# Graph-network layer with residual layernorm: completion waits between the Pool set-up instructions of the prep phase, reviewed with the edge and node phases they feed

A Trainium2 kernel in raw Bass, reviewed for correctness before it was run.

## The reference

~~~python
import numpy as np
import jax
import jax.numpy as jnp
def _softmax(x, axis=-1):
    return jax.nn.softmax(x, axis=axis)
def _gelu(x):
    return jax.nn.gelu(x, approximate=True)
def _silu(x):
    return jax.nn.silu(x)
def _sigmoid(x):
    return jax.nn.sigmoid(x)
def _layernorm(x, axis=-1, eps=1e-05):
    m = jnp.mean(x, axis=axis, keepdims=True)
    v = jnp.var(x, axis=axis, keepdims=True)
    return (x - m) / jnp.sqrt(v + eps)
def _scatter_add(tgt, idx, src, axis=0):
    return tgt.at[idx].add(src)
def _segment_sum(src, seg, n):
    return jax.ops.segment_sum(src, seg, n)
kernel_name = 'mk_gnn_resnorm_d1_gnn_r8_9dfea2'
def setup_inputs(seed: int=0):
    np.random.seed(seed)
    _w = jnp.asarray
    def _rec_inputs():
        import jax
        import jax.numpy as jnp
        _gk = jax.random.key(seed)
        x = -0.0004287 + 1 * jax.random.normal(jax.random.fold_in(_gk, 1), (12500, 160), jnp.float32)
        src = jax.random.randint(jax.random.fold_in(_gk, 2), (400000,), 0, 12500, jnp.int32)
        dst = jnp.minimum((12500 * jax.random.uniform(jax.random.fold_in(_gk, 3), (400000,)) ** 2.0).astype(jnp.int32), 99999)
        _o = jnp.argsort(dst, stable=True)
        src = src[_o]
        dst = dst[_o]
        edge_attr_10 = jax.random.uniform(jax.random.fold_in(_gk, 12), (400000, 10), jnp.float32, 0.0, 1)
        edge_attr_4 = 0.000486536 + 0.999406 * jax.random.normal(jax.random.fold_in(_gk, 13), (400000, 4), jnp.float32)
        node_vec1 = -0.00786984 + 0.999612 * jax.random.normal(jax.random.fold_in(_gk, 14), (12500, 1), jnp.float32)
        node_vec1_n2 = -0.00786984 + 0.999612 * jax.random.normal(jax.random.fold_in(_gk, 15), (12500, 1), jnp.float32)
        node_vec1_n3 = -0.00786984 + 0.999612 * jax.random.normal(jax.random.fold_in(_gk, 16), (12500, 1), jnp.float32)
        return (x, src, dst, edge_attr_10, edge_attr_4, node_vec1, node_vec1_n2, node_vec1_n3)
    x, src, dst, edge_attr_10, edge_attr_4, node_vec1, node_vec1_n2, node_vec1_n3 = _rec_inputs()
    def _L0_gnn_setup():
        import jax, jax.numpy as jnp
        import numpy as np
        N = 3125
        E = 50000
        S = 64
        V = 32
        NB = 10
        H = 100
        WN = 192
        MID = 96
        NUM_NEIGHBORS = 16.0
        C_S = float(np.sin(np.pi / 8.0))
        C_X = float(np.cos(np.pi / 8.0))
        SQRT3 = float(np.sqrt(3.0))
        def fctp_scalar_attr(xs, xv, attr, Ws, Wv):
            s = xs * attr @ Ws
            v = jnp.einsum('nuc,uo->noc', xv * attr[:, :, None], Wv)
            return (s, v)
        key = jax.random.key(seed)
        k = jax.random.split(key, 24)
        def w(i, shape):
            return jax.random.normal(k[i], shape, jnp.float32) / np.sqrt(float(shape[0]))
        return {'node_input': jax.random.normal(k[0], (N, S + 3 * V), jnp.float32), 'node_attr': jax.random.normal(k[1], (N, 1), jnp.float32), 'node_crystal_attr': jax.random.normal(k[2], (N, 1), jnp.float32), 'sym_mask': jax.random.normal(k[3], (N, 1), jnp.float32), 'edge_attr': jax.random.normal(k[4], (E, 4), jnp.float32), 'edge_length_embedded': jax.random.uniform(k[5], (E, NB), dtype=jnp.float32), 'edge_src': jax.random.randint(k[6], (E,), 0, N), 'edge_dst': jax.random.randint(k[7], (E,), 0, N), 'Ws_sc_a': w(8, (S, S)), 'Wv_sc_a': w(9, (V, V)), 'Ws_sc_c': w(10, (S, S)), 'Wv_sc_c': w(11, (V, V)), 'Ws_l1_a': w(12, (S, S)), 'Wv_l1_a': w(13, (V, V)), 'Ws_l1_c': w(14, (S, S)), 'Wv_l1_c': w(15, (V, V)), 'W_fc1': w(16, (NB, H)), 'W_fc2': w(17, (H, WN)), 'Ws_l2_a': w(18, (MID, MID)), 'Wv_l2_a': w(19, (MID, MID)), 'Ws_l2_c': w(20, (MID, MID)), 'Wv_l2_c': w(21, (MID, MID)), 'Ws_l3': w(22, (MID, S)), 'Wv_l3': w(23, (MID, V))}
    _L0_gnn_all = _L0_gnn_setup()
    _L0_gnn_in = {k: v for k, v in _L0_gnn_all.items() if k in ('Ws_sc_a', 'Wv_sc_a', 'Ws_sc_c', 'Wv_sc_c', 'Ws_l1_a', 'Wv_l1_a', 'Ws_l1_c', 'Wv_l1_c', 'W_fc1', 'W_fc2', 'Ws_l2_a', 'Wv_l2_a', 'Ws_l2_c', 'Wv_l2_c', 'Ws_l3', 'Wv_l3')}
    del _L0_gnn_all
    return {'x': x, 'src': src, 'dst': dst, 'edge_attr_10': edge_attr_10, 'edge_attr_4': edge_attr_4, 'node_vec1': node_vec1, 'node_vec1_n2': node_vec1_n2, 'node_vec1_n3': node_vec1_n3, 'L0_gnn_Ws_sc_a': _L0_gnn_in['Ws_sc_a'], 'L0_gnn_Wv_sc_a': _L0_gnn_in['Wv_sc_a'], 'L0_gnn_Ws_sc_c': _L0_gnn_in['Ws_sc_c'], 'L0_gnn_Wv_sc_c': _L0_gnn_in['Wv_sc_c'], 'L0_gnn_Ws_l1_a': _L0_gnn_in['Ws_l1_a'], 'L0_gnn_Wv_l1_a': _L0_gnn_in['Wv_l1_a'], 'L0_gnn_Ws_l1_c': _L0_gnn_in['Ws_l1_c'], 'L0_gnn_Wv_l1_c': _L0_gnn_in['Wv_l1_c'], 'L0_gnn_W_fc1': _L0_gnn_in['W_fc1'], 'L0_gnn_W_fc2': _L0_gnn_in['W_fc2'], 'L0_gnn_Ws_l2_a': _L0_gnn_in['Ws_l2_a'], 'L0_gnn_Wv_l2_a': _L0_gnn_in['Wv_l2_a'], 'L0_gnn_Ws_l2_c': _L0_gnn_in['Ws_l2_c'], 'L0_gnn_Wv_l2_c': _L0_gnn_in['Wv_l2_c'], 'L0_gnn_Ws_l3': _L0_gnn_in['Ws_l3'], 'L0_gnn_Wv_l3': _L0_gnn_in['Wv_l3']}
def reference(x, src, dst, edge_attr_10, edge_attr_4, node_vec1, node_vec1_n2, node_vec1_n3, L0_gnn_Ws_sc_a, L0_gnn_Wv_sc_a, L0_gnn_Ws_sc_c, L0_gnn_Wv_sc_c, L0_gnn_Ws_l1_a, L0_gnn_Wv_l1_a, L0_gnn_Ws_l1_c, L0_gnn_Wv_l1_c, L0_gnn_W_fc1, L0_gnn_W_fc2, L0_gnn_Ws_l2_a, L0_gnn_Wv_l2_a, L0_gnn_Ws_l2_c, L0_gnn_Wv_l2_c, L0_gnn_Ws_l3, L0_gnn_Wv_l3):
    import jax
    import jax.numpy as jnp
    def _L0_gnn_ref(node_input, node_attr, node_crystal_attr, sym_mask, edge_attr, edge_length_embedded, edge_src, edge_dst, Ws_sc_a, Wv_sc_a, Ws_sc_c, Wv_sc_c, Ws_l1_a, Wv_l1_a, Ws_l1_c, Wv_l1_c, W_fc1, W_fc2, Ws_l2_a, Wv_l2_a, Ws_l2_c, Wv_l2_c, Ws_l3, Wv_l3):
        import jax, jax.numpy as jnp
        import numpy as np
        N = 3125
        E = 50000
        S = 64
        V = 32
        NB = 10
        H = 100
        WN = 192
        MID = 96
        NUM_NEIGHBORS = 16.0
        C_S = float(np.sin(np.pi / 8.0))
        C_X = float(np.cos(np.pi / 8.0))
        SQRT3 = float(np.sqrt(3.0))
        def fctp_scalar_attr(xs, xv, attr, Ws, Wv):
            s = xs * attr @ Ws
            v = jnp.einsum('nuc,uo->noc', xv * attr[:, :, None], Wv)
            return (s, v)
        n = node_input.shape[0]
        xs = node_input[:, :S]
        xv = node_input[:, S:].reshape(n, V, 3)
        ssa, sva = fctp_scalar_attr(xs, xv, node_attr, Ws_sc_a, Wv_sc_a)
        ssc, svc = fctp_scalar_attr(xs, xv, node_crystal_attr, Ws_sc_c, Wv_sc_c)
        s_s, s_v = (ssa + ssc, sva + svc)
        l1a_s, l1a_v = fctp_scalar_attr(xs, xv, node_attr, Ws_l1_a, Wv_l1_a)
        l1c_s, l1c_v = fctp_scalar_attr(xs, xv, node_crystal_attr, Ws_l1_c, Wv_l1_c)
        x1s, x1v = (l1a_s + l1c_s, l1a_v + l1c_v)
        weight = jax.nn.silu(edge_length_embedded @ W_fc1) @ W_fc2
        w0 = weight[:, :S]
        w1 = weight[:, S:2 * S]
        w2 = weight[:, 2 * S:2 * S + V]
        w3 = weight[:, 2 * S + V:]
        gs = x1s[edge_src]
        gv = x1v[edge_src]
        e_s = edge_attr[:, :1]
        e_v = edge_attr[:, 1:]
        mid0a = w0 * gs * e_s
        mid0b = w3 * (jnp.einsum('euc,ec->eu', gv, e_v) / SQRT3)
        mid1a = w1[:, :, None] * gs[:, :, None] * e_v[:, None, :]
        mid1b = w2[:, :, None] * gv * e_s[:, :, None]
        edge_feat = jnp.concatenate([mid0a, mid0b, mid1a.reshape(-1, 3 * S), mid1b.reshape(-1, 3 * V)], axis=-1)
        agg = jax.ops.segment_sum(edge_feat, edge_dst, num_segments=n) / np.sqrt(NUM_NEIGHBORS)
        m_s = agg[:, :MID]
        m_v = agg[:, MID:].reshape(n, MID, 3)
        l2a_s, l2a_v = fctp_scalar_attr(m_s, m_v, node_attr, Ws_l2_a, Wv_l2_a)
        l2c_s, l2c_v = fctp_scalar_attr(m_s, m_v, node_crystal_attr, Ws_l2_c, Wv_l2_c)
        m_s, m_v = (l2a_s + l2c_s, l2a_v + l2c_v)
        o_s, o_v = fctp_scalar_attr(m_s, m_v, sym_mask, Ws_l3, Wv_l3)
        out_s = C_S * s_s + C_X * o_s
        out_v = C_S * s_v + C_X * o_v
        return jnp.concatenate([out_s, out_v.reshape(n, 3 * V)], axis=-1)
    x = _layernorm(x + _L0_gnn_ref(x, node_vec1, node_vec1_n2, node_vec1_n3, edge_attr_4, edge_attr_10, src, dst, L0_gnn_Ws_sc_a, L0_gnn_Wv_sc_a, L0_gnn_Ws_sc_c, L0_gnn_Wv_sc_c, L0_gnn_Ws_l1_a, L0_gnn_Wv_l1_a, L0_gnn_Ws_l1_c, L0_gnn_Wv_l1_c, L0_gnn_W_fc1, L0_gnn_W_fc2, L0_gnn_Ws_l2_a, L0_gnn_Wv_l2_a, L0_gnn_Ws_l2_c, L0_gnn_Wv_l2_c, L0_gnn_Ws_l3, L0_gnn_Wv_l3), axis=-1)
    return x
_drawn_inputs = setup_inputs
def setup_inputs(seed=0):
    import zlib
    import numpy as np
    out = dict(_drawn_inputs(seed))
    spreads = {}
    factors = {}
    for name, (base, spread) in spreads.items():
        noise = np.random.default_rng([zlib.crc32(name.encode()), seed]).standard_normal(out[name].shape)
        drawn = base * np.exp(spread * noise) if base else spread * noise
        out[name] = jnp.asarray(drawn.astype(out[name].dtype))
    for name, factor in factors.items():
        out[name] = (out[name] * factor).astype(out[name].dtype)
    return out
~~~

## The kernel before

This version failed with a data race:

~~~text
RaceCondition: Serialization hazard (Pool instruction with Q7 core 0 writing SBUF partitions 64-79 then Pool instruction with Q7 core 4 writing SBUF partitions 64-79): the earlier instruction is Pool instruction #6 and engine Pool is only synchronized with Pool instructions through #4 when the current instruction issues; two Q7 cores both reading, or both writing, the same 16 SBUF partitions at the same time can corrupt data and hang the Pool engine (seen on trn2 hardware). Make the Pool engine wait for the earlier instruction's completion before it issues the current one.
Earlier instruction:
I-305 :  PL Memset out=[dt.float32@rowscale_set+64:[[1, 32], [1, 1]]] mode=Const constant=1058262330  update:S[scale_set]++1
Current instruction:
I-306 :  PL Iota out=[dt.float32@iota32_set:[[32, 128], [1, 32]]] pattern=[[1, 32]] base=0 channel_multiplier=0 
~~~

~~~python
from contextlib import ExitStack
import concourse.bass as bass
from concourse import mybir
F32, I32 = mybir.dt.float32, mybir.dt.int32
ALU, ACT, AX = mybir.AluOpType, mybir.ActivationFunctionType, mybir.AxisListType
N, E, S, V, NB, H = 12500, 400000, 64, 32, 10, 100
MID = S + V
D = S + 3 * V
VS = 3 * V
P = 128
NT = -(-N // P)
NP = NT * P
CH = 7
NCH = NT // CH
TILES = E // P
GT = (3, 2)
SUB = sum(GT)
NSUB = 5
ST = SUB * NSUB
NSB = TILES // ST
NG = 2 * NSUB
WIN = 32
SLOTS = NP // WIN
C_S, C_X = 0.3826834323650898, 0.9238795325112867
NEIGHBORS = 16.0
EPS = 1e-5
def prep_phase(nc, q, keep):
    with ExitStack() as ctx:
        sb = lambda name, shape, dt=F32: ctx.enter_context(nc.sbuf_tensor(name, shape, dt))
        sem = lambda name: ctx.enter_context(nc.semaphore(name))
        xTa = [sb(f"xTa{b}", [P, CH * P]) for b in range(2)]
        xTb = [sb(f"xTb{b}", [V, CH * P]) for b in range(2)]
        attrs = [sb(f"attrs{b}", [P, CH, 3]) for b in range(2)]
        wl1a = sb("wl1a", [P, 2 * D])
        wl1b = sb("wl1b", [V, 2 * S])
        part = [sb(f"part{b}", [P, D]) for b in range(2)]
        x1 = [sb(f"x1_{b}", [P, CH, D]) for b in range(2)]
        dst = sb("dst_rows_sb", [NSB, ST * P], I32)
        first, last = sb("first", [NSB, NG]), sb("last", [NSB, NG])
        firsti, sloti = sb("firsti", [NSB, NG], I32), sb("sloti", [NSB, NG], I32)
        span, spani = sb("span", [NSB, NG]), sb("spani", [NSB, NG], I32)
        slotf = sb("slotf", [NSB, NG])
        ftab, itab = sb("ftab_sb", [NSB, 2 * NG]), sb("itab_sb", [NSB, 2 * NG], I32)
        l2T = sb("l2T_sb", [MID, 4 * MID])
        l3 = sb("l3_sb", [MID, S + V])
        rowscale = sb("rowscale", [MID, 1])
        node_ps = [ctx.enter_context(nc.psum_tensor(f"node_ps{b}", [P, 512], F32)) for b in range(2)]
        w3_ps = ctx.enter_context(nc.psum_tensor("w3_ps", [MID, 512], F32))
        weights_in = sem("weights_in")
        x_in = [sem(f"x_in{b}") for b in range(2)]
        dst_in, l_in, chain = sem("dst_in"), sem("l_in"), sem("chain")
        node_mm = sem("node_mm")
        part_done = sem("part_done")
        x1_done = sem("x1_done")
        x1_free = sem("x1_free")
        x1_out = sem("x1_out")
        w3_mm, tab_done, tab_out, scale_set = sem("w3_mm"), sem("tab_done"), sem("tab_out"), sem("scale_set")
        block = ctx.enter_context(nc.Block())
        @block.sync
        def _(sp):
            def load(c, b):
                sp.dma_start(xTa[b][:], q["xT"][0:P, bass.ds(c * (CH * P), CH * P)]).then_inc(x_in[b], 16)
                sp.dma_start(xTb[b][:], q["xT"][P:D, bass.ds(c * (CH * P), CH * P)]).then_inc(x_in[b], 16)
                sp.dma_start(attrs[b][:], q["attrs"][:, bass.ds(c * CH, CH), :]).then_inc(x_in[b], 16)
            sp.dma_start(wl1a[:], q["wl1a"]).then_inc(weights_in, 16)
            sp.dma_start(wl1b[:], q["wl1b"]).then_inc(weights_in, 16)
            for b in range(2):
                load(b, b)
            with sp.Fori(0, NCH // 2 - 1) as i:
                for b in range(2):
                    sp.wait_ge(x1_done, (2 * i + b + 1) * CH + 2)
                    load(2 * i + b + 2, b)
        @block.scalar
        def _(act):
            act.dma_start(dst[:], q["dst_rows"]).then_inc(dst_in, 16)
            for to, of in ((l2T, "l2T"), (l3, "l3"), (keep["wsca"], "wsca"), (keep["wscb"], "wscb"),
                           (keep["iden"], "iden")):
                act.dma_start(to[:], q[of]).then_inc(l_in, 16)
            with act.Fori(0, NCH // 2) as i:
                for u in range(2 * CH):
                    b, t = u // CH, u % CH
                    n = i * (2 * CH) + u
                    act.wait_ge(node_mm, n + 1)
                    act.wait_ge(x1_done, n + 1)
                    nc.scalar.activation(part[u % 2][:], node_ps[u % 2][:, 0:D], ACT.Copy,
                                         scale=attrs[b][:, t, 0:1]).then_inc(part_done, 1)
            act.wait_ge(l_in, 80)
            act.wait_ge(tab_done, 1)
            act.dma_start(q["ftab"], ftab[:]).then_inc(tab_out, 16)
            act.dma_start(q["itab"], itab[:]).then_inc(tab_out, 16)
            act.wait_ge(tab_out, 32)
        @block.tensor
        def _(pe):
            pe.wait_ge(weights_in, 32)
            with pe.Fori(0, NCH // 2) as i:
                for u in range(2 * CH):
                    b, t = u // CH, u % CH
                    n = i * (2 * CH) + u
                    if t == 0:
                        pe.wait_ge(x_in[b], i * 48 + 48)
                    pe.wait_ge(x1_done, n + 1)
                    ps = node_ps[u % 2][:, 0:2 * D]
                    nc.tensor.matmul(ps, xTa[b][:, t * P:(t + 1) * P], wl1a[:], start=True, stop=False,
                                     skip_group_check=True)
                    nc.tensor.matmul(ps.rearrange("p (k d) -> p k d", k=2)[:, :, VS:D],
                                     xTb[b][:, t * P:(t + 1) * P], wl1b[:], start=False, stop=True,
                                     skip_group_check=True).then_inc(node_mm, 1)
            pe.wait_ge(l_in, 80)
            for k in range(2):
                nc.tensor.matmul(w3_ps[:, k * S:(k + 1) * S], l2T[:, k * MID:(k + 1) * MID], l3[:, 0:S],
                                 start=True, stop=True)
            for k in range(2):
                mm = nc.tensor.matmul(w3_ps[:, 2 * S + k * V:2 * S + (k + 1) * V],
                                      l2T[:, (2 + k) * MID:(3 + k) * MID], l3[:, S:], start=True, stop=True)
            mm.then_inc(w3_mm, 1)
        @block.gpsimd
        def _(pool):
            nc.gpsimd.memset(rowscale[0:S, :], 1.0).then_inc(scale_set, 1)
            nc.gpsimd.memset(rowscale[S:MID, :], float(3.0 ** -0.5)).then_inc(scale_set, 1)
            nc.gpsimd.iota(keep["iota32"][:], pattern=[[1, WIN]], base=0, channel_multiplier=0,
                           allow_small_or_imprecise_dtypes=True)
            for blk in range(P // WIN):
                nc.gpsimd.iota(keep["iota_row"][blk * WIN:(blk + 1) * WIN, :], pattern=[[1, 1]], base=0,
                               channel_multiplier=1, allow_small_or_imprecise_dtypes=True)
            nc.gpsimd.memset(keep["agg"][:], 0.0)
            with pool.Fori(0, NCH // 2) as i:
                for b in range(2):
                    pool.wait_ge(x1_done, (2 * i + b + 1) * CH + 2)
                    pool.dma_start(q["x1_rows"][:, bass.ds((2 * i + b) * CH, CH), :], x1[b][:]).then_inc(x1_out, 16)
                    pool.wait_ge(x1_out, (2 * i + b + 1) * 16)
                    nc.gpsimd.sem_inc(x1_free, 1)
        @block.vector
        def _(dve):
            links = [0]
            def link(ins):
                links[0] += 1
                ins.then_inc(chain, 1)
                dve.wait_ge(chain, links[0])
            nc.vector.sem_inc(x1_done, 2)
            nc.vector.sem_inc(x1_free, 2)
            with dve.Fori(0, NCH // 2) as i:
                for u in range(2 * CH):
                    b, t = u // CH, u % CH
                    n = i * (2 * CH) + u
                    dve.wait_ge(part_done, n + 1)
                    if t == 0:
                        dve.wait_ge(x1_free, 2 * i + b + 1)
                    nc.vector.scalar_tensor_tensor(
                        x1[b][:, t, :], node_ps[u % 2][:, D:2 * D], attrs[b][:, t, 1:2], part[u % 2][:],
                        ALU.mult, ALU.add).then_inc(x1_done, 1)
            dve.wait_ge(dst_in, 16)
            nodes = dst[:].rearrange("p (s e) -> p s e", s=NSUB)
            for to, op in ((first, ALU.min), (last, ALU.max)):
                kinds = to[:].rearrange("p (s k) -> p s k", k=2)
                nc.vector.tensor_reduce(kinds[:, :, 0:1], nodes[:, :, 0:GT[0] * P], AX.X, op)
                link(nc.vector.tensor_reduce(kinds[:, :, 1:2], nodes[:, :, GT[0] * P:], AX.X, op))
            for to in (first, last):
                link(nc.vector.tensor_scalar(to[:], to[:], 0.0, float(N - 1), ALU.max, ALU.min))
            nc.vector.tensor_copy(firsti[:], first[:])
            link(nc.vector.tensor_tensor(span[:], last[:], first[:], ALU.subtract))
            link(nc.vector.tensor_copy(spani[:], span[:]))
            link(nc.vector.tensor_single_scalar(sloti[:], firsti[:], 5, ALU.arith_shift_right))
            nc.vector.tensor_single_scalar(itab[:, NG:], spani[:], 5, ALU.arith_shift_right)
            link(nc.vector.tensor_copy(slotf[:], sloti[:]))
            nc.vector.tensor_copy(ftab[:, 0:NG], first[:])
            nc.vector.tensor_scalar(ftab[:, NG:], slotf[:], float(WIN), None, ALU.mult)
            nc.vector.tensor_scalar(itab[:, 0:NG], slotf[:], float(MID), None, ALU.mult).then_inc(tab_done, 1)
            dve.wait_ge(w3_mm, 1)
            dve.wait_ge(scale_set, 2)
            nc.vector.tensor_scalar(keep["w3s"][:], w3_ps[:, 0:2 * S], rowscale[:], None, ALU.mult)
            nc.vector.tensor_copy(keep["w3v"][:], w3_ps[:, 2 * S:2 * S + 2 * V])
def edge_phase(nc, q, keep):
    with ExitStack() as ctx:
        sb = lambda name, shape, dt=F32: ctx.enter_context(nc.sbuf_tensor(name, shape, dt))
        ps = lambda name, cols: ctx.enter_context(nc.psum_tensor(name, [P, cols], F32))
        sem = lambda name: ctx.enter_context(nc.semaphore(name))
        agg = keep["agg"]
        w1 = sb("w1", [P, NSUB * H])
        w2 = sb("w2", [H, 2 * MID])
        swap = sb("swap", [P, 3 * P])
        src = [sb(f"src{b}", [P, ST], I32) for b in range(2)]
        dsti = [sb(f"dsti{b}", [P, ST], I32) for b in range(2)]
        ea = [sb(f"ea{b}", [P, ST, 4]) for b in range(2)]
        tab = [sb(f"tab{b}", [P, 2 * NG]) for b in range(2)]
        regs_row = [sb(f"regs_row{b}", [1, 2 * NG], I32) for b in range(2)]
        elen = [sb(f"elen{b}", [P, SUB * P]) for b in range(2)]
        gat = sb("gat", [P, ST, D])
        hid = [sb(f"hid{k}", [H, GT[k] * P]) for k in range(2)]
        feat = [sb(f"feat{k}", [P, GT[k], 2, D]) for k in range(2)]
        hot = [sb(f"hot{k}", [P, GT[k], WIN]) for k in range(2)]
        sel = [sb(f"sel{k}", [P, GT[k], 4, WIN]) for k in range(2)]
        dstf = sb("dstf", [P, ST])
        rel = [sb(f"rel{b}", [P, ST]) for b in range(2)]
        off = [sb(f"off{b}", [P, ST]) for b in range(2)]
        wrap, beyond = sb("wrap", [P, ST]), sb("beyond", [P, ST])
        row = [sb(f"row{b}", [P, ST]) for b in range(2)]
        m = sb("m", [P, NG])
        keep_lo = [sb(f"keep_lo{b}", [P, NG]) for b in range(2)]
        keep_hi = [sb(f"keep_hi{b}", [P, NG]) for b in range(2)]
        stage = [sb(f"stage{k}", [P, VS]) for k in range(2)]
        xrel, xoff, xrow, xa = sb("xrel", [P, GT[0]]), sb("xoff", [P, GT[0]]), sb("xrow", [P, GT[0]]), sb("xa", [P, GT[0]])
        xhot = sb("xhot", [P, GT[0], WIN])
        xsel = sb("xsel", [P, GT[0], 4, WIN])
        xstage = sb("xstage", [P, VS])
        hid_ps = [ps(f"hid_ps{k}", 512) for k in range(2)]
        wgt_ps = [ps("wgt_ps0", 1024), ps("wgt_ps1", 512)]
        win_ps = [ps(f"win_ps{k}", 512) for k in range(2)]
        xwin_ps = ps("xwin_ps", 512)
        const_in, w1_zero = sem("const_in"), sem("w1_zero")
        src_in = [sem(f"src_in{b}") for b in range(2)]
        edge_in = [sem(f"edge_in{b}") for b in range(2)]
        row_in = [sem(f"row_in{b}") for b in range(2)]
        len_in = [sem(f"len_in{b}") for b in range(2)]
        gat_in = [sem(f"gat_in{j}") for j in range(NG)]
        hid_mm = sem("hid_mm")
        silu_done = sem("silu_done")
        wgt_mm = sem("wgt_mm")
        feat_done = sem("feat_done")
        sel_done = sem("sel_done")
        win_mm = sem("win_mm")
        stage_done = sem("stage_done")
        swap_mm = sem("swap_mm")
        agg_done = sem("agg_done")
        slots_seen = sem("slots_seen")
        hot_done, prep, rows_done = sem("hot_done"), sem("prep"), sem("rows_done")
        x_ready, x_win, x_stage, x_swap, x_chain = (sem(n) for n in ("x_ready", "x_win", "x_stage", "x_swap", "x_chain"))
        block = ctx.enter_context(nc.Block())
        def tile0(j):
            return (j // 2) * SUB + (j % 2) * GT[0]
        @block.sync
        def _(sp):
            def load(n, b):
                row0 = bass.ds(n, 1)
                sp.dma_start(src[b][:], q["src_cols"][row0].rearrange("a p t -> p (a t)")).then_inc(src_in[b], 16)
                sp.dma_start(dsti[b][:], q["dst_cols"][row0].rearrange("a p t -> p (a t)")).then_inc(edge_in[b], 16)
                sp.dma_start(ea[b][:].rearrange("p t c -> p (t c)"),
                             q["ea"][row0].rearrange("a p t -> p (a t)")).then_inc(edge_in[b], 16)
                sp.dma_start(tab[b][:], q["ftab"][row0, :].to_broadcast([P, 2 * NG])).then_inc(edge_in[b], 16)
                sp.dma_start(regs_row[b][:], q["itab"][row0, :]).then_inc(row_in[b], 16)
                sp.dma_start(elen[b][0:NSUB * NB, :],
                             q["elen"][row0].rearrange("a p e -> p (a e)")).then_inc(len_in[b], 16)
            sp.dma_start(w2[:], q["w2"]).then_inc(const_in, 16)
            sp.dma_start(swap[:], q["swap"]).then_inc(const_in, 16)
            sp.wait_ge(w1_zero, 3)
            for s in range(NSUB):
                sp.dma_start(w1[s * NB:(s + 1) * NB, s * H:(s + 1) * H], q["w1"]).then_inc(const_in, 16)
            for b in range(2):
                load(b, b)
            with sp.Fori(0, (NSB - 3) // 2) as i:
                for b in range(2):
                    sp.wait_ge(agg_done, (2 * i + b + 1) * NG + 2)
                    load(2 * i + b + 2, b)
            sp.wait_ge(agg_done, (NSB - 2) * NG + 2)
            load(NSB - 1, 0)
        def superblocks(eng, body):
            with eng.Fori(0, NSB // 2) as i:
                for b in range(2):
                    body(2 * i + b, i, b, False)
            body(NSB - 1, NSB // 2, 0, True)
        @block.gpsimd
        def _(pool):
            nc.gpsimd.memset(w1[:], 0.0).then_inc(w1_zero, 1)
            for b in range(2):
                nc.gpsimd.memset(elen[b][:], 0.0).then_inc(w1_zero, 1)
            def body(n, i, b, last):
                pool.wait_ge(src_in[b], i * 16 + 16)
                for j in range(NG):
                    pool.wait_ge(feat_done, n * NG + j + 1)
                    nc.gpsimd.sem_inc(slots_seen, 1)
                    for t in range(tile0(j), tile0(j) + GT[j % 2]):
                        nc.gpsimd.indirect_dma_start(
                            out=gat[:, t, :], out_offset=None, in_=q["x1"],
                            in_offset=bass.IndirectOffsetOnAxis(ap=src[b][:, t:t + 1], axis=0)
                        ).then_inc(gat_in[j], 16)
            superblocks(pool, body)
        @block.scalar
        def _(act):
            nc.scalar.sem_inc(silu_done, 2)
            def silu(g, k):
                act.wait_ge(hid_mm, g + 1)
                act.wait_ge(wgt_mm, g + 1)
                nc.scalar.activation(hid[k][:], hid_ps[k][0:H, 0:GT[k] * P], ACT.Silu).then_inc(silu_done, 1)
            def body(n, i, b, last):
                for j in range(NG):
                    g, k = n * NG + j, j % 2
                    if not (last and j + 3 >= NG):
                        silu(g + 3, (j + 3) % 2)
                    act.wait_ge(win_mm, g + 3)
                    act.wait_ge(swap_mm, g + 1)
                    nc.scalar.activation(stage[k][:], win_ps[k][:, 0:VS], ACT.Copy).then_inc(stage_done, 1)
            for g in range(3):
                silu(g, g % 2)
            superblocks(act, body)
        @block.tensor
        def _(pe):
            nc.tensor.sem_inc(wgt_mm, 2)
            nc.tensor.sem_inc(win_mm, 2)
            nc.tensor.sem_inc(swap_mm, 2)
            extra_reg = pe.alloc_register("pe_extra")
            count = pe.alloc_register("pe_count")
            pe.reg_mov(count, 0)
            pe.wait_ge(const_in, 16 * (2 + NSUB))
            def hidden(g, j, b, i):
                k = j % 2
                if j == 0:
                    pe.wait_ge(len_in[b], i * 16 + 16)
                pe.wait_ge(silu_done, g + 1)
                nc.tensor.matmul(hid_ps[k][0:H, 0:GT[k] * P], w1[:, (j // 2) * H:(j // 2 + 1) * H],
                                 elen_of(b, j), start=True, stop=True).then_inc(hid_mm, 1)
            def elen_of(b, j):
                c0 = (j % 2) * GT[0] * P
                return elen[b][:, c0:c0 + GT[j % 2] * P]
            def weights(g, k):
                pe.wait_ge(silu_done, g + 3)
                pe.wait_ge(feat_done, g + NG - 1)
                for t in range(GT[k]):
                    mm = nc.tensor.matmul(wgt_ps[k][:, t * 256:t * 256 + 2 * MID], hid[k][:, t * P:(t + 1) * P],
                                          w2[:], start=True, stop=True)
                mm.then_inc(wgt_mm, 1)
            def window(to, one_hot, k):
                for t in range(GT[k]):
                    for c in range(4):
                        mm = nc.tensor.matmul(to[c * WIN:(c + 1) * WIN, 0:D], one_hot[:, t, c, :],
                                              feat[k][:, t, min(c, 1), :], start=t == 0, stop=t == GT[k] - 1,
                                              tile_position=(0, c * WIN))
                return mm
            def swapped(to, of):
                for c in range(3):
                    mm = nc.tensor.matmul(to[:, D:D + V], swap[:, c * P:(c + 1) * P], of[:, c * V:(c + 1) * V],
                                          start=c == 0, stop=c == 2)
                return mm
            for g in range(2):
                hidden(g, g, 0, 0)
            weights(0, 0)
            hidden(2, 2, 0, 0)
            weights(1, 1)
            def body(n, i, b, last):
                pe.wait_ge(row_in[b], i * 16 + 16)
                for j in range(NG):
                    g, k = n * NG + j, j % 2
                    pe.wait_ge(feat_done, g + NG + 1)
                    pe.wait_ge(sel_done, g + 1)
                    pe.wait_ge(agg_done, g + 1)
                    window(win_ps[k], sel[k], k).then_inc(win_mm, 1)
                    if not (last and j + 2 >= NG):
                        weights(g + 2, k)
                    if not (last and j + 3 >= NG):
                        j3 = (j + 3) % NG
                        over = j + 3 >= NG
                        hidden(g + 3, j3, (b + 1) % 2 if over else b, (i + b if over else i))
                    pe.wait_ge(stage_done, g + 1)
                    swapped(win_ps[k], stage[k]).then_inc(swap_mm, 1)
                    pe.reg_load(extra_reg, regs_row[b][0:1, NG + j:NG + j + 1])
                    extra = pe.snap(extra_reg, min_val=0, max_val=SLOTS)
                    with pe.If(extra > 0):
                        with pe.Fori(0, extra) as _w:
                            pe.reg_add(count, count, 1)
                            pe.wait_ge(x_ready, pe.snap(count))
                            window(xwin_ps, xsel, k).then_inc(x_win, 1)
                            pe.wait_ge(x_stage, pe.snap(count))
                            swapped(xwin_ps, xstage).then_inc(x_swap, 1)
            superblocks(pe, body)
        @block.vector
        def _(dve):
            nc.vector.sem_inc(feat_done, NG)
            nc.vector.sem_inc(agg_done, 2)
            slot_reg, extra_reg = dve.alloc_register("dve_slot"), dve.alloc_register("dve_extra")
            count = dve.alloc_register("dve_count")
            dve.reg_mov(count, 0)
            PREP = 4
            def kinds(ap):
                v = ap.rearrange("p (s t) -> p s t", t=SUB)
                return v[:, :, 0:GT[0]], v[:, :, GT[0]:]
            def rows(n, i, b):
                dve.wait_ge(edge_in[b], i * 48 + 48)
                first = tab[b][:, 0:NG].rearrange("p (s k) -> p s k", k=2)
                slot0 = tab[b][:, NG:].rearrange("p (s k) -> p s k", k=2)
                nc.vector.tensor_copy(dstf[:], dsti[b][:])
                nc.vector.tensor_tensor(m[:], tab[b][:, 0:NG], tab[b][:, NG:], ALU.subtract).then_inc(prep, 1)
                dve.wait_ge(prep, n * PREP + 1)
                for k in range(2):
                    shape = [P, NSUB, GT[k]]
                    nc.vector.tensor_tensor(kinds(rel[b][:])[k], kinds(dstf[:])[k],
                                            first[:, :, k:k + 1].to_broadcast(shape), ALU.subtract)
                    nc.vector.tensor_tensor(kinds(off[b][:])[k], kinds(dstf[:])[k],
                                            slot0[:, :, k:k + 1].to_broadcast(shape), ALU.subtract)
                nc.vector.tensor_scalar(keep_lo[b][:], m[:], keep["iota_row"][:], None, ALU.is_le)
                nc.vector.tensor_scalar(keep_hi[b][:], m[:], keep["iota_row"][:], None, ALU.is_gt).then_inc(prep, 1)
                dve.wait_ge(prep, n * PREP + 2)
                nc.vector.tensor_scalar(wrap[:], off[b][:], float(WIN), -float(WIN), ALU.is_ge, ALU.mult)
                nc.vector.tensor_scalar(beyond[:], rel[b][:], float(WIN), 1000.0, ALU.is_ge, ALU.mult).then_inc(prep, 1)
                dve.wait_ge(prep, n * PREP + 3)
                nc.vector.tensor_tensor(wrap[:], wrap[:], beyond[:], ALU.add).then_inc(prep, 1)
                dve.wait_ge(prep, n * PREP + 4)
                nc.vector.tensor_tensor(row[b][:], off[b][:], wrap[:], ALU.add).then_inc(rows_done, 1)
                dve.wait_ge(rows_done, n + 1)
            def one_hot(to, rows_of, k):
                shape = [P, GT[k], WIN]
                return nc.vector.tensor_tensor(to[:, 0:GT[k], :], keep["iota32"][:, None, :].to_broadcast(shape),
                                               rows_of[:, :, None].to_broadcast(shape), ALU.is_equal)
            def scaled(to, hots, b, t0, k):
                shape = [P, GT[k], 4, WIN]
                return nc.vector.tensor_tensor(to[:, 0:GT[k]], hots[:, 0:GT[k], None, :].to_broadcast(shape),
                                               ea[b][:, t0:t0 + GT[k], :, None].to_broadcast(shape), ALU.mult)
            def block_of(g, n, i, b, j):
                k, t0 = j % 2, tile0(j)
                if j == 0:
                    rows(n, i, b)
                dve.wait_ge(win_mm, g + 1)
                one_hot(hot[k], row[b][:, t0:t0 + GT[k]], k).then_inc(hot_done, 1)
                dve.wait_ge(wgt_mm, g + 3)
                dve.wait_ge(gat_in[j], n * (16 * GT[k]) + 16 * GT[k])
                T = GT[k]
                w = wgt_ps[k][:].rearrange("p (t c) -> p t c", c=256)[:, 0:T, :]
                rows_g = gat[:, t0:t0 + T, :]
                nc.vector.tensor_tensor(
                    feat[k][:, :, :, VS:D], w[:, :, 0:2 * S].rearrange("p t (h s) -> p t h s", h=2),
                    rows_g[:, :, None, VS:D].to_broadcast([P, T, 2, S]), ALU.mult)
                for h in range(2):
                    f = nc.vector.tensor_tensor(
                        feat[k][:, :, h, 0:VS].rearrange("p t (c u) -> p t c u", c=3),
                        w[:, :, None, 2 * S + h * V:2 * S + (h + 1) * V].to_broadcast([P, T, 3, V]),
                        rows_g[:, :, 0:VS].rearrange("p t (c u) -> p t c u", c=3), ALU.mult)
                f.then_inc(feat_done, 1)
                dve.wait_ge(hot_done, g + 1)
                scaled(sel[k], hot[k], b, t0, k).then_inc(sel_done, 1)
            def add_window(win, col, b, j):
                for half, mask in ((0, keep_lo), (1, keep_hi)):
                    to = agg[:, bass.ds(col + half * MID, MID)]
                    last = nc.vector.scalar_tensor_tensor(to, win[:, VS:D + V], mask[b][:, j:j + 1], to,
                                                          ALU.mult, ALU.add)
                return last
            def more_windows(b, j, extra):
                k, t0 = j % 2, tile0(j)
                T = GT[k]
                tiles = slice(t0, t0 + T)
                with dve.If(extra > 0):
                    nc.vector.tensor_copy(xrel[:, 0:T], rel[b][:, tiles])
                    nc.vector.tensor_copy(xoff[:, 0:T], off[b][:, tiles])
                    nc.vector.drain()
                    with dve.Fori(0, extra) as _w:
                        dve.reg_add(count, count, 1)
                        dve.reg_add(slot_reg, slot_reg, MID)
                        for a in (xrel, xoff):
                            nc.vector.tensor_scalar(a[:, 0:T], a[:, 0:T], -float(WIN), None, ALU.add)
                        nc.vector.drain()
                        for of, lim, op, val in ((xoff, float(WIN), ALU.is_ge, -float(WIN)),
                                                 (xrel, float(WIN), ALU.is_ge, 1000.0),
                                                 (xrel, 0.0, ALU.is_lt, 1000.0)):
                            nc.vector.tensor_scalar(xa[:, 0:T], of[:, 0:T], lim, val, op, ALU.mult)
                            nc.vector.drain()
                            nc.vector.tensor_tensor(xrow[:, 0:T], xoff[:, 0:T] if of is xoff else xrow[:, 0:T],
                                                    xa[:, 0:T], ALU.add)
                            nc.vector.drain()
                        one_hot(xhot, xrow[:, 0:T], k)
                        nc.vector.drain()
                        scaled(xsel, xhot, b, t0, k).then_inc(x_ready, 1)
                        dve.wait_ge(x_win, dve.snap(count))
                        nc.vector.tensor_copy(xstage[:], xwin_ps[:, 0:VS]).then_inc(x_stage, 1)
                        dve.wait_ge(x_swap, dve.snap(count))
                        add_window(xwin_ps, dve.snap(slot_reg, min_val=0, max_val=(SLOTS - 2) * MID), b, j)
                        nc.vector.drain()
            def body(n, i, b, last):
                dve.wait_ge(row_in[b], i * 16 + 16)
                for j in range(NG):
                    g = n * NG + j
                    if not (last and j + 1 >= NG):
                        if j + 1 < NG:
                            block_of(g + 1, n, i, b, j + 1)
                        else:
                            block_of(g + 1, n + 1, i + b, (b + 1) % 2, 0)
                    dve.reg_load(slot_reg, regs_row[b][0:1, j:j + 1])
                    dve.reg_load(extra_reg, regs_row[b][0:1, NG + j:NG + j + 1])
                    col = dve.snap(slot_reg, min_val=0, max_val=(SLOTS - 2) * MID)
                    extra = dve.snap(extra_reg, min_val=0, max_val=SLOTS)
                    dve.wait_ge(swap_mm, g + 3)
                    dve.wait_ge(agg_done, g + 2)
                    add_window(win_ps[j % 2], col, b, j).then_inc(agg_done, 1)
                    more_windows(b, j, extra)
            block_of(0, 0, 0, 0, 0)
            superblocks(dve, body)
def node_phase(nc, q, keep):
    with ExitStack() as ctx:
        sb = lambda name, shape, dt=F32: ctx.enter_context(nc.sbuf_tensor(name, shape, dt))
        psum = lambda name: ctx.enter_context(nc.psum_tensor(name, [P, 512], F32))
        sem = lambda name: ctx.enter_context(nc.semaphore(name))
        agg = keep["agg"]
        W4 = P // WIN
        xTa = [sb(f"n_xTa{b}", [P, CH * P]) for b in range(2)]
        xTb = [sb(f"n_xTb{b}", [V, CH * P]) for b in range(2)]
        attrs = [sb(f"n_attrs{b}", [P, CH, 3]) for b in range(2)]
        res = [sb(f"res{b}", [P, CH, D]) for b in range(2)]
        scales = [sb(f"scales{b}", [P, CH, 4]) for b in range(2)]
        packed = [sb(f"packed{b}", [P, W4 * MID]) for b in range(2)]
        aggT = [sb(f"aggT{b}", [MID, 4, P]) for b in range(2)]
        stats = [sb(f"stats{b}", [P, 6]) for b in range(2)]
        moments = [sb(f"moments{b}", [P, CH, 2]) for b in range(2)]
        rstd = [sb(f"rstd{b}", [P, CH]) for b in range(2)]
        shift = [sb(f"shift{b}", [P, CH]) for b in range(2)]
        epst = sb("epst", [P, 1])
        turn_ps = [psum(f"turn_ps{b}") for b in range(2)]
        self_ps = [psum(f"self_ps{b}") for b in range(2)]
        out_ps = [psum(f"out_ps{b}") for b in range(2)]
        x_in = [sem(f"n_x_in{b}") for b in range(2)]
        packed_done = sem("packed_done")
        turn_mm = sem("turn_mm")
        turned = sem("turned")
        self_mm = sem("self_mm")
        out_mm = sem("out_mm")
        sum_done = sem("sum_done")
        chain, tail, tail2 = sem("n_chain"), sem("tail"), sem("tail2")
        std_done, shift_done, norm_done, stored = sem("std_done"), sem("shift_done"), sem("norm_done"), sem("stored")
        free = sem("n_free")
        eps_set = sem("eps_set")
        block = ctx.enter_context(nc.Block())
        def chunks(eng, body):
            with eng.Fori(0, NCH // 2) as i:
                for b in range(2):
                    body(2 * i + b, i, b)
        @block.sync
        def _(sp):
            def load(c, b):
                sp.dma_start(xTa[b][:], q["xT"][0:P, bass.ds(c * (CH * P), CH * P)]).then_inc(x_in[b], 16)
                sp.dma_start(xTb[b][:], q["xT"][P:D, bass.ds(c * (CH * P), CH * P)]).then_inc(x_in[b], 16)
                sp.dma_start(attrs[b][:], q["attrs"][:, bass.ds(c * CH, CH), :]).then_inc(x_in[b], 16)
                sp.dma_start(res[b][:], q["x_rows"][:, bass.ds(c * CH, CH), :]).then_inc(x_in[b], 16)
            def store(c, b):
                sp.wait_ge(norm_done, (c + 1) * CH)
                sp.dma_start(q["out_rows"][:, bass.ds(c * CH, CH), :], res[b][:]).then_inc(stored, 16)
                sp.wait_ge(stored, (c + 1) * 16)
            for b in range(2):
                load(b, b)
            with sp.Fori(0, NCH // 2 - 1) as i:
                for b in range(2):
                    store(2 * i + b, b)
                    load(2 * i + b + 2, b)
            for b in range(2):
                store(NCH - 2 + b, b)
        @block.gpsimd
        def _(pool):
            nc.gpsimd.memset(epst[:], EPS).then_inc(eps_set, 1)
            def body(c, i, b):
                for t in range(CH):
                    u = b * CH + t
                    n = i * (2 * CH) + u
                    pool.wait_ge(turn_mm, n + 1)
                    nc.gpsimd.tensor_copy(packed[u % 2][:], agg[:, bass.ds(n * (W4 * MID), W4 * MID)]
                                          ).then_inc(packed_done, 1)
            chunks(pool, body)
        @block.tensor
        def _(pe):
            nc.tensor.sem_inc(turn_mm, 2)
            nc.tensor.sem_inc(out_mm, 2)
            def body(c, i, b):
                pe.wait_ge(x_in[b], i * 64 + 64)
                for t in range(CH):
                    u = b * CH + t
                    n = i * (2 * CH) + u
                    pe.wait_ge(packed_done, n + 1)
                    pe.wait_ge(turned, n + 1)
                    for w in range(W4):
                        mm = nc.tensor.transpose(turn_ps[u % 2][0:MID, w * P:(w + 1) * P],
                                                 packed[u % 2][:, w * MID:(w + 1) * MID], keep["iden"][:])
                    mm.then_inc(turn_mm, 1)
                    pe.wait_ge(sum_done, n + 1)
                    ps = self_ps[u % 2][:, 0:2 * D]
                    nodes = slice(t * P, (t + 1) * P)
                    nc.tensor.matmul(ps, xTa[b][:, nodes], keep["wsca"][:], start=True, stop=False,
                                     skip_group_check=True)
                    nc.tensor.matmul(ps.rearrange("p (k d) -> p k d", k=2)[:, :, VS:D], xTb[b][:, nodes],
                                     keep["wscb"][:], start=False, stop=True, skip_group_check=True
                                     ).then_inc(self_mm, 1)
                    pe.wait_ge(turned, n + 3)
                    po = out_ps[u % 2][:, 0:2 * D].rearrange("p (k d) -> p k d", k=2)
                    nc.tensor.matmul(po[:, :, VS:D], aggT[u % 2][:, 0, :], keep["w3s"][:], start=True, stop=True,
                                     skip_group_check=True)
                    for v in range(3):
                        mm = nc.tensor.matmul(po[:, :, v * V:(v + 1) * V], aggT[u % 2][:, 1 + v, :], keep["w3v"][:],
                                              start=False, stop=True, skip_group_check=True)
                    mm.then_inc(out_mm, 1)
            chunks(pe, body)
        @block.scalar
        def _(act):
            nc.scalar.sem_inc(turned, 2)
            act.wait_ge(eps_set, 1)
            def body(c, i, b):
                for t in range(CH):
                    u = b * CH + t
                    n = i * (2 * CH) + u
                    act.wait_ge(turn_mm, n + 3)
                    act.wait_ge(out_mm, n + 1)
                    nc.scalar.activation(aggT[u % 2][:].rearrange("m q (w r) -> m w q r", w=W4),
                                         turn_ps[u % 2][0:MID, :].rearrange("m (w q r) -> m w q r", w=W4, q=4),
                                         ACT.Copy).then_inc(turned, 1)
                act.wait_ge(tail, c + 1)
                nc.scalar.activation(rstd[b][:], moments[b][:, :, 1], ACT.Sqrt, bias=epst[:]).then_inc(std_done, 1)
                act.wait_ge(shift_done, c + 1)
                for t in range(CH):
                    nc.scalar.activation(res[b][:, t, :], res[b][:, t, :], ACT.Identity, scale=rstd[b][:, t:t + 1],
                                         bias=shift[b][:, t:t + 1]).then_inc(norm_done, 1)
            chunks(act, body)
        @block.vector
        def _(dve):
            nc.vector.sem_inc(sum_done, 2)
            def body(c, i, b):
                dve.wait_ge(x_in[b], i * 64 + 64)
                nc.vector.tensor_scalar(scales[b][:, :, 0:2], attrs[b][:, :, 0:2], C_S, None, ALU.mult)
                nc.vector.scalar_tensor_tensor(scales[b][:, :, 2:4], attrs[b][:, :, 0:2], C_X / NEIGHBORS ** 0.5,
                                               attrs[b][:, :, 2:3].to_broadcast([P, CH, 2]), ALU.mult, ALU.mult
                                               ).then_inc(chain, 1)
                for t in range(CH):
                    u = b * CH + t
                    n = i * (2 * CH) + u
                    x = res[b][:, t, :]
                    steps = c * (4 * CH) + 4 * t + c + 1
                    dve.wait_ge(self_mm, n + 1)
                    for h in range(4):
                        dve.wait_ge(chain, steps + h)
                        if h == 2:
                            dve.wait_ge(out_mm, n + 3)
                        of = self_ps if h < 2 else out_ps
                        s = nc.vector.scalar_tensor_tensor(x, of[u % 2][:, (h % 2) * D:(h % 2 + 1) * D],
                                                           scales[b][:, t, h:h + 1], x, ALU.mult, ALU.add
                                                           ).then_inc(chain, 1)
                    dve.wait_ge(chain, steps + 4)
                    nc.vector.bn_stats(stats[u % 2][:], x).then_inc(sum_done, 1)
                    nc.vector.drain()
                    agg_ins = nc.vector.bn_aggr(moments[b][:, t, :], stats[u % 2][:])
                agg_ins.then_inc(tail, 1)
                dve.wait_ge(std_done, c + 1)
                nc.vector.reciprocal(rstd[b][:], rstd[b][:]).then_inc(tail2, 1)
                dve.wait_ge(tail2, c + 1)
                nc.vector.scalar_tensor_tensor(shift[b][:], moments[b][:, :, 0], -1.0, rstd[b][:], ALU.mult, ALU.mult
                                               ).then_inc(shift_done, 1)
            chunks(dve, body)
def build(nc, a, out):
    q = dict(a)
    x1 = nc.dram_tensor("x1", [NP, D], F32, kind="Internal").ap()
    q["x1"] = x1
    q["x1_rows"] = x1.rearrange("(t p) d -> p t d", p=P)
    q["x_rows"] = a["x"].rearrange("(t p) d -> p t d", p=P)
    q["out_rows"] = out.rearrange("(t p) d -> p t d", p=P)
    q["ftab"] = nc.dram_tensor("ftab", [NSB, 2 * NG], F32, kind="Internal").ap()
    q["itab"] = nc.dram_tensor("itab", [NSB, 2 * NG], I32, kind="Internal").ap()
    with ExitStack() as ctx:
        sb = lambda name, shape: ctx.enter_context(nc.sbuf_tensor(name, shape, F32))
        keep = {
            "agg": sb("agg", [P, SLOTS * MID]),
            "iota32": sb("iota32", [P, WIN]), "iota_row": sb("iota_row", [P, 1]),
            "wsca": sb("wsca_sb", [P, 2 * D]), "wscb": sb("wscb_sb", [V, 2 * S]), "iden": sb("iden_sb", [P, P]),
            "w3s": sb("w3s", [MID, 2 * S]), "w3v": sb("w3v", [MID, 2 * V]),
        }
        prep_phase(nc, q, keep)
        edge_phase(nc, q, keep)
        node_phase(nc, q, keep)
def kernel(**inputs):
    import numpy as np
    import concourse.bacc as bacc
    from concourse.bass_utils import run_bass_kernel_spmd as run
    a = {k: np.asarray(v) for k, v in inputs.items()}
    w = {k[len("L0_gnn_"):]: v for k, v in a.items() if k.startswith("L0_gnn_")}
    def columns(x):
        v = x[:, S:].reshape(-1, V, 3).transpose(0, 2, 1).reshape(-1, VS)
        return np.concatenate([v, x[:, :S]], axis=1)
    def padded(x):
        out = np.zeros((NP,) + x.shape[1:], x.dtype)
        out[:N] = x
        return out
    def diagonal(kind):
        out = np.zeros((D, 2, D), np.float32)
        for h, name in enumerate("ac"):
            for c in range(3):
                out[c * V:(c + 1) * V, h, c * V:(c + 1) * V] = w[f"Wv_{kind}_{name}"]
            out[VS:, h, VS:] = w[f"Ws_{kind}_{name}"]
        return out[:P].reshape(P, 2 * D), out[P:, :, VS:].reshape(V, 2 * S)
    xp = padded(columns(a["x"]))
    attrs = np.stack([padded(a[k][:, 0]) for k in ("node_vec1", "node_vec1_n2", "node_vec1_n3")], axis=1)
    swap = np.zeros((P, 3, P), np.float32)
    for c in range(3):
        for r in range(WIN):
            swap[r, c, (1 + c) * WIN + r] = swap[(1 + c) * WIN + r, c, r] = 1.0
    l1, sc = diagonal("l1"), diagonal("sc")
    arrays = {
        "x": xp, "xT": xp.T, "attrs": attrs.reshape(NT, P, 3).transpose(1, 0, 2),
        "src_cols": a["src"].reshape(NSB, ST, P).transpose(0, 2, 1),
        "dst_cols": a["dst"].reshape(NSB, ST, P).transpose(0, 2, 1),
        "dst_rows": a["dst"].reshape(NSB, ST * P),
        "ea": a["edge_attr_4"].reshape(NSB, ST, P, 4).transpose(0, 2, 1, 3).reshape(NSB, P, ST * 4),
        "elen": a["edge_attr_10"].reshape(NSB, NSUB, SUB * P, NB).transpose(0, 1, 3, 2).reshape(NSB, NSUB * NB, SUB * P),
        "wl1a": l1[0], "wl1b": l1[1], "wsca": sc[0], "wscb": sc[1],
        "w1": w["W_fc1"], "w2": w["W_fc2"],
        "l2T": np.stack([w[k].T for k in ("Ws_l2_a", "Ws_l2_c", "Wv_l2_a", "Wv_l2_c")], axis=1).reshape(MID, 4 * MID),
        "l3": np.concatenate([w["Ws_l3"], w["Wv_l3"]], axis=1),
        "swap": swap.reshape(P, 3 * P), "iden": np.eye(P, dtype=np.float32),
    }
    nc = bacc.Bacc("TRN2", target_bir_lowering=False, num_devices=1)
    aps, feed = {}, {}
    for name, x in arrays.items():
        feed[f"in_{name}"] = np.ascontiguousarray(x)
        aps[name] = nc.dram_tensor(f"in_{name}", x.shape, mybir.dt.from_np(x.dtype), kind="ExternalInput").ap()
    out = nc.dram_tensor("out_0", (NP, D), F32, kind="ExternalOutput").ap()
    build(nc, aps, out)
    got = run(nc, [feed], core_ids=[0]).results[0]["out_0"][:N]
    return np.concatenate([got[:, VS:], got[:, :VS].reshape(N, 3, V).transpose(0, 2, 1).reshape(N, VS)], axis=1)
~~~

## The change

The prep phase fills its constants on the Pool engine: a per-row scale, two iota tables and a zeroed accumulator. Some of these instructions start at partition 32, 64 or 96, so different Q7 cores reach the same partitions in consecutive instructions. The change gives the iota instructions an increment of `scale_set`, as the two `rowscale` memsets already had, and makes Pool wait for each increment before issuing the next set-up instruction, so no two of them overlap. The edge phase (gather, weight, windowed segment sum) and the node phase (projection, residual, layernorm) stay as they were.

~~~diff
--- before.py
+++ after.py
@@ -115,14 +115,18 @@
             mm.then_inc(w3_mm, 1)
         @block.gpsimd
         def _(pool):
             nc.gpsimd.memset(rowscale[0:S, :], 1.0).then_inc(scale_set, 1)
+            pool.wait_ge(scale_set, 1)
             nc.gpsimd.memset(rowscale[S:MID, :], float(3.0 ** -0.5)).then_inc(scale_set, 1)
+            pool.wait_ge(scale_set, 2)
             nc.gpsimd.iota(keep["iota32"][:], pattern=[[1, WIN]], base=0, channel_multiplier=0,
-                           allow_small_or_imprecise_dtypes=True)
+                           allow_small_or_imprecise_dtypes=True).then_inc(scale_set, 1)
             for blk in range(P // WIN):
+                pool.wait_ge(scale_set, 3 + blk)
                 nc.gpsimd.iota(keep["iota_row"][blk * WIN:(blk + 1) * WIN, :], pattern=[[1, 1]], base=0,
-                               channel_multiplier=1, allow_small_or_imprecise_dtypes=True)
+                               channel_multiplier=1, allow_small_or_imprecise_dtypes=True).then_inc(scale_set, 1)
+            pool.wait_ge(scale_set, 3 + P // WIN)
             nc.gpsimd.memset(keep["agg"][:], 0.0)
             with pool.Fori(0, NCH // 2) as i:
                 for b in range(2):
                     pool.wait_ge(x1_done, (2 * i + b + 1) * CH + 2)
~~~

## The check

The check is the build for the chip, then a run in the instruction-level simulator with its race detector on. The run must end, and the outputs must be finite and agree with the reference within bounds. The ways it can end:

A. it passes
B. a data race: two accesses to the same memory (SBUF, PSUM or DRAM) that nothing orders, a PSUM bank conflict among them
C. a semaphore race: a wait that different increments can meet, or an increment or clear that is not ordered with a wait and can change what the wait sees
D. deadlock or hang: instructions wait on each other for ever, whether the build finds the cycle, the simulator stops, or the run times out
E. NaN or inf turns up in an output or on the way
F. wrong values: finite, but they differ from the reference by more than the check allows
G. a read of memory that was never written or still holds another tile's data, or an access out of bounds
H. the build refuses the kernel: no space, an operand or instruction that the hardware rules do not allow, or a check of the builder such as low-precision accumulation
I. the chip stops the program with an error

## The review, before the run

**The changed Pool chain.** `scale_set` goes 1, 2 (memsets), 3 (`iota32`), 4 to 7 (four `iota_row` blocks). The waits are 1, 2, `3 + blk` = 3..6, then `3 + P // WIN` = 7 before the `agg` memset. Every shifted-partition instruction is now separated from its neighbours.
- Only Pool increments `scale_set`, in a forced order. `dve.wait_ge(scale_set, 2)` therefore still means both `rowscale` memsets are done.
- Later Pool work (`agg`, `w1`, `elen`, `epst`, `packed`) starts at partition 0 over 128 partitions, so core and partition agree.

**Prep, safe.**
- `x1_done` starts at 2. PE and ACT wait for `n + 1`, which frees `node_ps` and `part` of tile n-2.
- `x1_free` starts at 2. DVE waits for c+1, so the store of chunk c-2 is done.
- `l_in` is 5×16 = 80, and `tab_out` 32 is waited before the phase ends.

**Space, safe.** `agg` takes 392·96·4 = 150,528 bytes per partition. About 3 KB of other kept tensors and about 44 KB of edge tensors fit. The edge phase uses 2+3+2+1 = 8 PSUM banks.

**Edge, safe.**
- `const_in` reaches 16·7 = 112.
- `gat_in[j]` waits for all 16·GT per trip. Pool reuses `gat` after `feat_done` ≥ g+1, which means group g-10 is done.
- `hid_ps`, `wgt_ps`, `win_ps`, `stage`, `sel` and `feat` each have a two-group lag that the initial increments match.
- Tracing g = 0, 1, 2 and the last superblock finds no cycle of waits.
- `swap` yields the dot product in channel 0 and the scaled vectors in channels 1 to 3. The `row`, `keep_lo` and `keep_hi` wrap logic is right.
- Near node 12500 there are about 16 edges per node, so 384 edges span about 24 nodes. `extra` should be 0.

**Node, safe.**
- `chain` advances 29 per chunk, matching `steps`.
- `out_ps` starts one group over the bank. The `start=False` writes then land on cleared bits and overwrite, as the Trainium skill's "PSUM — Partial Sum Buffer" page states.
- `res`, `rstd` and `shift` are reused only after the store.

**Least trusted: `regs_row[b]`, read by PE and reloaded by SP.** SP writes it in `load(2 * i + b + 2, b)` after `sp.wait_ge(agg_done, (2 * i + b + 1) * NG + 2)`. For superblock 0 that is `agg_done` ≥ 12, met by the add of group 9.

That add waits for `swap_mm` ≥ 12, which is `swapped(win_ps[k], stage[k]).then_inc(swap_mm, 1)` of group 9. PE issues `pe.reg_load(extra_reg, regs_row[b][0:1, NG + j:NG + j + 1])` only after that matmul.

PE's next increments come later: `win_mm`, `wgt_mm` and `hid_mm` of the following group. Neither DVE's add for group 9 nor SP's wait depends on them. DVE's earlier `block_of` for group 10 needs only weights 10 and window 8, both before this read.

So when SP reloads `regs_row[0]` for superblock 2, it is ordered after PE's matmul but not after PE's read of column 19. This is an unordered read then write of the same SBUF bytes, and it recurs at each reload. In time the read almost surely comes first, so values would be right. A detector that follows semaphores would still object.

DVE's own `reg_load`s precede its add and are safe. Groups j < 9 are safe because later PE increments cover them.

A related weakness: `more_windows` reads `ea[b]` after `agg_done` has been incremented. It is reached only when `extra > 0`.

The remaining doubt is whether a register load counts as an access for the detector. No line of code orders it.

Chances: A 0.38, B 0.47, C 0.03, D 0.03, E 0.01, F 0.04, G 0.02, H 0.01, I 0.01.

Forecast: B

## The result

The version failed with a data race.

~~~text
RaceCondition: Single-core race (core 0)
WRITE(regs_row0) without proper synchronization with prior op READ(regs_row0) which is PE_sequencer instruction #580, but this WRITE is only synchronized with PE_sequencer instructions through #579. The current op is SDMA packets on HWDGE queue of SP (qSPDynamicHW) engines 0 (#67 on engine 0).
Prior Instruction I-1805 :  PE TensorLoad out=[R[PE_pe_extra]] in=[dt.int32@regs_row0_set+19:[[20, 1], [1, 1]]] 
Current Instruction I-538 :  SP DMACopy out=[dt.int32@regs_row0_set:[[20, 1], [1, 20]], R64[SP_bcreg0_lo:SP_bcreg0_hi]] in=[dt.int32@itab_set:R[SP_tmp_535][[20, 1], [1, 20]], R64[SP_bcreg0_lo:SP_bcreg0_hi]] queue=qSPDynamicHW mode=Copy oob_is_err=True cce_op=AluOpType.bypass single_packet=False ant_dge_precooked=True  update:S[row_in0]+=16
  Fil
~~~

## The repair

A later version passed the same check. Against the failing version:

~~~diff
--- before.py
+++ after.py
@@ -225,7 +225,7 @@
         stage_done = sem("stage_done")
         swap_mm = sem("swap_mm")
         agg_done = sem("agg_done")
-        slots_seen = sem("slots_seen")
+        slots_seen, counts_read = sem("slots_seen"), sem("counts_read")
         hot_done, prep, rows_done = sem("hot_done"), sem("prep"), sem("rows_done")
         x_ready, x_win, x_stage, x_swap, x_chain = (sem(n) for n in ("x_ready", "x_win", "x_stage", "x_swap", "x_chain"))
         block = ctx.enter_context(nc.Block())
@@ -253,8 +253,10 @@
             with sp.Fori(0, (NSB - 3) // 2) as i:
                 for b in range(2):
                     sp.wait_ge(agg_done, (2 * i + b + 1) * NG + 2)
+                    sp.wait_ge(counts_read, 2 * i + b + 1)
                     load(2 * i + b + 2, b)
             sp.wait_ge(agg_done, (NSB - 2) * NG + 2)
+            sp.wait_ge(counts_read, NSB - 2)
             load(NSB - 1, 0)
         def superblocks(eng, body):
             with eng.Fori(0, NSB // 2) as i:
@@ -355,6 +357,8 @@
                     pe.wait_ge(stage_done, g + 1)
                     swapped(win_ps[k], stage[k]).then_inc(swap_mm, 1)
                     pe.reg_load(extra_reg, regs_row[b][0:1, NG + j:NG + j + 1])
+                    if j == NG - 1:
+                        nc.tensor.sem_inc(counts_read, 1)
                     extra = pe.snap(extra_reg, min_val=0, max_val=SLOTS)
                     with pe.If(extra > 0):
                         with pe.Fori(0, extra) as _w:
~~~

## Which parts matter

Each of these was run through the same check:

- only the part of the repair at lines 228 to 228 (from `slots_seen = sem("slots_seen")`) of the failing version: failed with a data race, as before
- the repair without its part at lines 256 to 258 (from `load(2 * i + b + 2, b)`) of the failing version: failed with a data race, as before
- the repair without its part at lines 358 to 358 (from `extra = pe.snap(extra_reg, min_val=0, max_val=SLOTS)`) of the failing version: deadlocked ("DeadlockException: Deadlock detected! / simulate(): machine quiescent with 5 timeline(s) still parked — deadlock: /   core 0 I-1113: parked on SemWait { wait: SyncWait { sync_type: semaphore, id: 135, ant_name: Some("hid_mm"), wait_mode: sem_ge_reg, wait_value: None, wait_reg: Some("Activation_tmp_1110") }, receive_overhead_ns: 4 }")

## Why

The fault is the reuse of `regs_row[b]` in the edge phase, which the change did not touch. The `itab` row of a superblock sits there. PE reads one extra-window count from it per group:

`pe.reg_load(extra_reg, regs_row[b][0:1, NG + j:NG + j + 1])`

SP refills the buffer in `load(2 * i + b + 2, b)`, guarded only by `sp.wait_ge(agg_done, (2 * i + b + 1) * NG + 2)`. With n = 2i + b this wait means that DVE has added the window of the last group of superblock n, j = 9.

For that group the order is:
- PE issues `swapped(win_ps[k], stage[k]).then_inc(swap_mm, 1)`, and only after it the register load.
- DVE passes `dve.wait_ge(swap_mm, g + 3)`, adds the window and increments `agg_done`.
- SP passes its wait and issues the DMA into `regs_row[b]`.

The chain from PE to SP leaves PE at the `swap_mm` increment, one step before the load. For j < 9 later PE increments stand behind the read. For j = 9 nothing on the path to SP does.

The message agrees. The prior read is `PE TensorLoad` from `regs_row0_set+19`, and 19 = NG + 9, so j = 9 and b = 0. The write is ordered after PE's sequencer only through #579, and the read is #580. The DMA's `itab` row comes from a register, which points to a load inside SP's loop rather than the final `load(NSB - 1, 0)`.

The repair adds a semaphore `counts_read`. PE increments it after the load of j = 9, and SP waits on it before refilling. After superblock n its value is n + 1, and the wait for load n + 2 is `2 * i + b + 1` = n + 1. The final load, superblock 124, reuses the buffer of superblock 122 and waits for `NSB - 2` = 123. The counts match. This adds the missing order and does not merely silence the check: PE announces that the read is behind it, and SP does not write earlier.

The partial runs show the wait and the increment are both needed:
- The semaphore declaration alone raced as before.
- Without the hunk at lines 256 to 258, which holds both SP waits, the kernel raced as before. The two waits were not run separately.
- Without the increment the kernel deadlocked. In code order, SP's `sp.wait_ge(counts_read, 2 * i + b + 1)` stands before its first in-loop load, that of superblock 2. It waits for 1, and nothing raises the semaphore. Later on its own engine, PE's `hidden` for the first group of superblock 2 waits for `len_in[b]`, which that load would raise. ACT's `silu` then waits for `hid_mm`, the wait the message prints. The other four parked timelines are not printed, so that middle link rests on the code.

The waits on `scale_set` have nothing to do with this race. The earlier Pool hazard is not reported again, and the repair leaves those lines as they are.

When `extra > 0` at j = 9, the read of `ea[b]` in `more_windows` follows the `agg_done` increment, and nothing in the code orders it before SP's reload. The repair does not order it either; the repaired version passed, and by the review's estimate `extra` should be 0 here.

## On a chip

Harm is unlikely on these inputs and no run shows any. By the code, PE needs only to reach its next sequencer instruction, while SP's write waits for the matmul, a DVE add and a DMA whose first byte takes about 0.6 µs by the Trainium skill's "DMA: Bandwidth & Descriptors" page; by the review's density estimate the old and new counts should also both be 0. With inputs whose counts differ, a late read could give PE another trip count than DVE, and their `x_ready` and `x_win` waits could then hang.

## The review in hindsight

The review named the right buffer, the right instruction pair and the right letter. The deciding step was to follow SP's wait back to its source on PE: "PE issues `pe.reg_load(extra_reg, regs_row[b][0:1, NG + j:NG + j + 1])` only after that matmul." It then asked whether any later PE increment feeds the wait, and found none for j = 9 while clearing j < 9. It predicted "column 19", which the message prints as `regs_row0_set+19`.

Its stated doubt, whether a register load counts as an access for the detector, was answered by the run: the `TensorLoad` is tracked on PE's sequencer. That doubt kept A at 0.38, close behind B at 0.47.

The remark that "In time the read almost surely comes first" is an inference; no run shown measures it. The clearance of the changed Pool waits held, since that hazard is not reported again.

## What to carry to other kernels

When a DMA refills a buffer, list every reader, register loads by the sequencers included, and look for each for an increment that fires only after the read is done and reaches the DMA's wait. For a read by an engine instruction, such an increment can be one attached to the instruction itself, to a later compute instruction of the same engine or to an explicit drain after it; a semaphore operation placed after it with no covering wait or drain between runs on the sequencer and does not wait for its completion. Here a trailing increment served because the register load is itself a sequencer instruction. An increment on the instruction just before the read does not cover it; look hardest at the last trip, where no later increment on the way to the DMA's wait may stand behind the read. Add the increment and the wait together: here the wait without the increment deadlocked, and the run with the waits taken out raced as before.
